# Two group-normalised attention layers with relative positions, residuals and LoRA

A Trainium2 kernel in raw Bass, and a series of changes to it. Each change is traced through the code, then its result is given.

The kernel runs two attention layers over 256 tokens of 192 channels, with one instruction stream per engine and semaphores written by hand. The sync queue loads inputs and weights; the vector engine makes the group statistics, the normalised input `xn`, the low halves of split values and the row maxima; gpsimd builds constants, inverse deviations and split maxima; the scalar engine copies results out of PSUM and takes exponentials. The tensor engine issues all products into the eight banks of `ps`, and many banks serve several purposes in turn. Each producer raises a semaphore on completion, and each consumer waits for a fixed count or for one computed from the layer, chunk, head or pair. The same waits keep a bank from being rewritten before its earlier contents have been read.

## The inputs

The reference program's inputs, by name, type and shape:

~~~text
x: float32 [1, 16, 16, 192]
L0_conv_wq: float32 [192, 192]
L0_conv_bq: float32 [192]
L0_conv_wk: float32 [192, 192]
L0_conv_bk: float32 [192]
L0_conv_wv: float32 [192, 192]
L0_conv_bv: float32 [192]
L0_conv_wo: float32 [192, 192]
L0_conv_bo: float32 [192]
L0_conv_rel_pos_h: float32 [31, 16]
L0_conv_rel_pos_w: float32 [31, 16]
L1_conv_W_qkv: float32 [576, 192]
L1_conv_b_qkv: float32 [576]
L1_conv_A_q: float32 [4, 192]
L1_conv_B_q: float32 [192, 4]
L1_conv_A_v: float32 [4, 192]
L1_conv_B_v: float32 [192, 4]
L1_conv_rel_h: float32 [31, 16]
L1_conv_rel_w: float32 [31, 16]
L1_conv_W_proj: float32 [192, 192]
L1_conv_b_proj: float32 [192]
~~~

## The kernel

This version passes the check below.

~~~python
from contextlib import ExitStack
import concourse.bass as bass
from concourse import mybir
F32 = mybir.dt.float32
F32R = mybir.dt.float32r
ALU = mybir.AluOpType
ACT = mybir.ActivationFunctionType
AX = mybir.AxisListType
LAYERS = 2
P = 128
HW = 16
T = HW * HW
TT = T // P
C = 192
CH = 96
NC = C // CH
NH = 12
D = C // NH
G4 = 4
NG = NH // G4
PAIRS = NH // 2
GROUP = C // 32
R = 2 * HW - 1
RANK = 4
EPS = 1e-5
SCALE = [float(D) ** 0.5, float(D) ** -0.5]
LORA_SCALE = 1.0 / RANK
VW = 32
def attention_layers(nc, x, w_in0, w_out0, w_in1, w_out1, lora, rel, out):
    ctx = ExitStack()
    with ctx:
        def sb(name, shape, dt=F32):
            return ctx.enter_context(nc.sbuf_tensor(name, shape, dt))
        def sem(name):
            return ctx.enter_context(nc.semaphore(name))
        ident = sb("ident", [P, P])
        ident_r = sb("ident_r", [P, P], F32R)
        busy = sb("busy", [P, P], mybir.dt.bfloat16)
        group = sb("group", [CH, CH])
        member = sb("member", [CH, GROUP])
        warm = sb("warm", [1, 1])
        pow_exp = sb("pow_exp", [CH, NC])
        onehot = sb("onehot", [P, HW, HW])
        head_mask = sb("head_mask", [P, G4])
        pick_q = sb("pick_q", [P, G4, 64], F32R)
        pick_k = sb("pick_k", [P, G4, 64], F32R)
        pick_rh = sb("pick_rh", [P, G4, 64], F32R)
        pick_rl = sb("pick_rl", [P, G4, 64], F32R)
        ones4_raw = sb("ones4_raw", [P, 2, P])
        ones4 = sb("ones4", [P, 2, P], F32R)
        win = [sb(f"win{l}", [CH + 1, NC, 3 * C]) for l in range(LAYERS)]
        wout = [sb(f"wout{l}", [P, 2, C]) for l in range(LAYERS)]
        lora_ab = sb("lora_ab", [RANK, 4, C])
        rel_raw = sb("rel_raw", [P, LAYERS, 2 * R])
        rel_hi = sb("rel_hi", [P, LAYERS, 2 * R], F32R)
        rel_lo = sb("rel_lo", [P, LAYERS, 2 * R], F32R)
        table = [sb(f"table{l}", [P, 2, 2, R, G4], F32R) for l in range(LAYERS)]
        xt = [sb(f"xt{l}", [CH, NC, T]) for l in range(LAYERS)]
        stats = sb("stats", [CH, LAYERS, NC, 6])
        spread = sb("spread", [CH, NC, GROUP, 6])
        eps_records = sb("eps_records", [CH, NC, GROUP, 6])
        mv = sb("mv", [CH, LAYERS, NC, 2])
        rstd = sb("rstd", [CH, LAYERS, NC])
        xn = sb("xn", [CH + 1, NC, T])
        zq = sb("zq", [P, NG, T], F32R)
        zk = sb("zk", [P, NG, T], F32R)
        va = sb("va", [P, TT, NH, VW])
        rr_hi = sb("rr_hi", [P, NG, T], F32R)
        rr_lo = sb("rr_lo", [P, NG, T], F32R)
        qs = sb("qs", [P, NH, T], F32R)
        ks = sb("ks", [P, NH, T], F32R)
        nm = sb("nm", [P, PAIRS, 2, TT])
        nmhl = sb("nmhl", [P, PAIRS, TT, 2, 2], F32R)
        nmt = sb("nmt", [P, PAIRS, T], F32R)
        pt = sb("pt", [P, PAIRS, 2, TT, T])
        ot = sb("ot", [P, NG, T])
        rinv = sb("rinv", [P, NG, TT, G4])
        on = sb("on", [P, TT, C])
        ont = sb("ont", [P, 2, T])
        res = sb("res", [P, TT, C])
        ps = ctx.enter_context(nc.psum_tensor("ps", [P, 8, 512], F32))
        ld_x, ld_rel, ld_lora, stored = (sem(n) for n in ("ld_x", "ld_rel", "ld_lora", "stored"))
        ld_win = [sem(f"ld_win{l}") for l in range(LAYERS)]
        ld_wout = [sem(f"ld_wout{l}") for l in range(LAYERS)]
        zeroed, made_ident, made_group, made_ones4, made_ones, made_va = (sem(n) for n in (
            "zeroed", "made_ident", "made_group", "made_ones4", "made_ones", "made_va"))
        made_member, made_mask, made_pick = (sem(n) for n in ("made_member", "made_mask", "made_pick"))
        pick_zero, made_keys, made_ident_r, made_busy = (sem(n) for n in (
            "pick_zero", "made_keys", "made_ident_r", "made_busy"))
        (gn_ps, qk_ps, v_ps, rel_ps, k_ps, q_ps, r_ps, s_ps, st_ps, nmt_ps, o_ps, oq_ps, ont_ps,
         y_ps, lora_ps) = (sem(n) for n in (
            "gn_ps", "qk_ps", "v_ps", "rel_ps", "k_ps", "q_ps", "r_ps", "s_ps", "st_ps", "nmt_ps",
            "o_ps", "oq_ps", "ont_ps", "y_ps", "lora_ps"))
        (warmed, xt_sb, relhi_sb, z_hi, rr_hi_sb, moved_act, nmt_sb, p_sb, ont_sb,
         ot_act, res_act) = (sem(n) for n in (
            "warmed", "xt_sb", "relhi_sb", "z_hi", "rr_hi_sb", "moved_act", "nmt_sb", "p_sb",
            "ont_sb", "ot_act", "res_act"))
        (rello_sb, tab_sb, bn, spread_sb, mv_sb, xn_sb, z_lo, v_sb, rr_lo_sb, moved_dve,
         max_sb, nm_hi, nm_lo, ot_sb, ri_sb, on_sb, wl_sb, res_dve) = (sem(n) for n in (
            "rello_sb", "tab_sb", "bn", "spread_sb", "mv_sb", "xn_sb", "z_lo", "v_sb",
            "rr_lo_sb", "moved_dve", "max_sb", "nm_hi", "nm_lo", "ot_sb", "ri_sb", "on_sb",
            "wl_sb", "res_dve"))
        rstd_sb = sem("rstd_sb")
        nmt_zero = sem("nmt_zero")
        X_BANK = [3, 4]
        GN_BANK = 6
        V_BANK = [3, 0]
        REL_BANK = 4
        K_BANK, Q_BANK, R_BANK = [0, 1, 2], [3, 5, 2], [4, 6, 7]
        S_BANK = [0, 1]
        ST_BANK = [3, 5]
        O_BANK, NM_BANK = [2, 2, 1], 7
        ONT_BANK = [7, 2]
        Y_BANK = 3
        LORA_BANK = [0, 7]
        ACT_MOVES = [("k", 0, 0), ("k", 1, 0), ("k", 1, 1), ("k", 2, 0), ("k", 2, 1),
                     ("q", 0, 0), ("r", 0, 0), ("q", 1, 0), ("q", 1, 1), ("r", 1, 0), ("r", 1, 1),
                     ("r", 2, 0), ("r", 2, 1), ("q", 2, 0), ("q", 2, 1)]
        DVE_MOVES = [("k", 0, 1), ("q", 0, 1), ("r", 0, 1)]
        BUSY_WITH_MAXIMA = [8, 5]
        BUSY_AT_START = 33
        BUSY_BEFORE_RECORDS, BUSY_BEFORE_QK = [0, 8], [18, 2]
        ON_ROWS = [P, C - P]
        out_tokens = out.rearrange("b h w c -> (b h w) c").rearrange("(t p) c -> p t c", p=P)
        block = ctx.enter_context(nc.Block())
        @block.sync
        def _(sp):
            sp.dma_start(xt[0][:, :, :], x.rearrange("(k p) t -> p k t", p=CH)).then_inc(ld_x, 16)
            for l, (w_in, w_out) in enumerate(((w_in0, w_out0), (w_in1, w_out1))):
                for ic in range(NC):
                    sp.dma_start(win[l][0:CH, ic, :], w_in[ic * CH:(ic + 1) * CH, :]).then_inc(ld_win[l], 16)
                sp.dma_start(win[l][CH:CH + 1, 0, :], w_in[C:C + 1, :]).then_inc(ld_win[l], 16)
                if l == 0:
                    sp.dma_start(rel_raw[:, :, :], rel).then_inc(ld_rel, 16)
                    sp.dma_start(lora_ab[:, :, :], lora).then_inc(ld_lora, 16)
                sp.dma_start(wout[l][:, 0, :], w_out[0:P, :]).then_inc(ld_wout[l], 16)
                sp.dma_start(wout[l][0:C - P, 1, :], w_out[P:C, :]).then_inc(ld_wout[l], 16)
                sp.dma_start(wout[l][C - P:C - P + 1, 1, :], w_out[C:C + 1, :]).then_inc(ld_wout[l], 16)
            sp.wait_ge(res_act, 1)
            sp.wait_ge(res_dve, 1)
            sp.dma_start(out_tokens, res[:, :, :]).then_inc(stored, 16)
            sp.wait_ge(stored, 16)
        def rel_src(which, half):
            v = ps[0:64, REL_BANK + 2 * which + half, 0:8 * NG * HW]
            if which == 0:
                return v.rearrange("p (h g w) -> p g h w", g=NG, w=HW)
            return v.rearrange("p (w g h) -> p g h w", g=NG, h=HW)
        def rel_dst(tile, which, half):
            v = tile[64 * which:64 * which + 64, :, :].rearrange("p g (h w) -> p g h w", w=HW)
            return v[:, :, 8 * half:8 * half + 8, :] if which == 0 else v[:, :, :, 8 * half:8 * half + 8]
        def chunk_rows(which, g):
            m = 64 * (g + NG * which)
            return ps[m % P:m % P + 64, m // P, 0:T]
        def move_args(l, move):
            kind, g, odd = move
            bank, tile, r, done = {"k": (K_BANK, ks, 0, k_ps), "q": (Q_BANK, qs, 0, q_ps),
                                   "r": (R_BANK, qs, 64, r_ps)}[kind]
            return (tile[r:r + 64, G4 * g + odd:G4 * g + odd + 3:2, :],
                    ps[64 * odd:64 * odd + 64, bank[g], :].rearrange("p (u t) -> p u t", t=T),
                    done, NG * l + g + 1)
        @block.gpsimd
        def _(pool):
            def inverse_deviation(l):
                pool.wait_ge(mv_sb, NC * l + NC)
                pool.tensor_tensor(rstd[:, l, :], mv[:, l, :, 1], pow_exp[:, :],
                                   ALU.pow).then_inc(rstd_sb, 1)
            pool.memset(ident[:, :], 0.0).then_inc(zeroed, 1)
            pool.wait_ge(zeroed, 1)
            pool.affine_select(out=ident[:, :], in_=ident[:, :], compare_op=ALU.not_equal, fill=1.0,
                               base=0, pattern=[[-1, P]], channel_multiplier=1).then_inc(made_ident, 1)
            pool.memset(group[:, :], 1.0).then_inc(zeroed, 1)
            pool.wait_ge(zeroed, 2)
            gv = group[:, :].rearrange("p (g k) -> p g k", k=GROUP)
            pool.affine_select(out=gv, in_=gv, compare_op=ALU.is_ge, fill=0.0, base=0,
                               pattern=[[-GROUP, CH // GROUP], [0, GROUP]],
                               channel_multiplier=1).then_inc(zeroed, 1)
            pool.wait_ge(zeroed, 3)
            pool.affine_select(out=gv, in_=gv, compare_op=ALU.is_ge, fill=0.0, base=GROUP - 1,
                               pattern=[[GROUP, CH // GROUP], [0, GROUP]],
                               channel_multiplier=-1).then_inc(made_group, 1)
            pool.memset(pow_exp[:, :], -0.5).then_inc(zeroed, 1)
            pool.memset(onehot[:, :, :], 0.0).then_inc(zeroed, 1)
            for n, steps in enumerate(([-1, 0], [0, -1], [-1, 0], [0, -1])):
                pool.wait_ge(zeroed, 5 + n)
                pool.affine_select(out=onehot[:, :, :], in_=onehot[:, :, :], compare_op=ALU.not_equal,
                                   fill=1.0, base=-(64 + D * n), pattern=[[s_, HW] for s_ in steps],
                                   channel_multiplier=1).then_inc(zeroed, 1)
            inverse_deviation(0)
            pool.wait_ge(xn_sb, NC)
            pool.memset(va[:, :, :, D:VW], 0.0).then_inc(zeroed, 1)
            pool.memset(ones4_raw[:, :, :], 1.0).then_inc(zeroed, 1)
            pool.wait_ge(zeroed, 11)
            pool.memset(va[:, :, :, D:D + 1], 1.0).then_inc(made_va, 1)
            pool.affine_select(out=ones4_raw[:, :, :], in_=ones4_raw[:, :, :],
                               compare_op=ALU.is_ge, fill=0.0, base=0, pattern=[[-2, 2], [0, P]],
                               channel_multiplier=1).then_inc(zeroed, 1)
            pool.wait_ge(zeroed, 12)
            pool.affine_select(out=ones4[:, :, :], in_=ones4_raw[:, :, :],
                               compare_op=ALU.is_ge, fill=0.0, base=1, pattern=[[2, 2], [0, P]],
                               channel_multiplier=-1).then_inc(made_ones4, 1)
            pool.memset(nmt[:, :, :].bitcast(F32), 0.0).then_inc(nmt_zero, 1)
            def split_maxima(l, p):
                by_tile = nm[:, p, :, :].rearrange("p a t -> p t a")
                pool.wait_ge(max_sb, NH * l + 2 * p + 2)
                pool.tensor_copy(nmhl[:, p, :, :, 0], by_tile).then_inc(nm_hi, 1)
                pool.wait_ge(nm_hi, PAIRS * l + p + 1)
                pool.tensor_tensor(nmhl[:, p, :, :, 1], by_tile, nmhl[:, p, :, :, 0].bitcast(F32),
                                   ALU.subtract).then_inc(nm_lo, 1)
            for p in range(PAIRS):
                split_maxima(0, p)
            inverse_deviation(1)
            for p in range(PAIRS):
                split_maxima(1, p)
        @block.scalar
        def _(act):
            def copy(dst, src, scale=1.0):
                return act.activation(dst, src, ACT.Copy, scale=scale)
            def layer_input():
                for ic in range(NC):
                    act.wait_ge(bn, NC + ic + 1)
                    copy(xt[1][:, ic, :], ps[0:CH, X_BANK[ic], 0:T]).then_inc(xt_sb, 1)
            act.activation(warm[:, :], nc.const_aps.scalar_like(0.0, warm[:, :]), ACT.Exp).then_inc(warmed, 1)
            act.wait_ge(made_ident, 1)
            by_head = ident[:, :].rearrange("p (s j c) -> p j s c", s=2, j=G4)
            by_pos = ident[:, :].rearrange("p (k j) -> p j k", j=G4)
            copy(ident_r[:, :], ident[:, :]).then_inc(made_ident_r, 1)
            for n in range(2):
                copy(pick_k[:, :, :].rearrange("p j (s r c) -> p r j s c", s=2, r=2)[:, n],
                     by_head).then_inc(made_pick, 1)
            act.wait_ge(ld_rel, 16)
            for l in range(LAYERS):
                copy(rel_hi[:, l, :], rel_raw[:, l, :], scale=1.0 / SCALE[l]).then_inc(relhi_sb, 1)
            for n in range(2):
                copy(pick_q[:, :, :].rearrange("p j (r s c) -> p r j s c", s=2, r=2)[:, n],
                     by_head).then_inc(made_pick, 1)
            copy(pick_rh[:, :, 0:32], by_pos).then_inc(made_pick, 1)
            copy(pick_rl[:, :, 32:64], by_pos).then_inc(made_pick, 1)
            def key_onehots(n):
                act.wait_ge(zeroed, 9)
                copy(ks[64:P, 3 * n:3 * n + 3, :], onehot[64:P, :, :].rearrange("p a b -> p (a b)")
                     .unsqueeze(1).to_broadcast([64, 3, T])).then_inc(made_keys, 1)
            def move(l, n):
                dst, src, done, count = move_args(l, ACT_MOVES[n])
                act.wait_ge(done, count)
                copy(dst, src).then_inc(moved_act, 1)
            def max_rows(l, p):
                if l == 0 and p == 0:
                    act.wait_ge(nmt_zero, 1)
                act.wait_ge(nmt_ps, PAIRS * l + p + 1)
                copy(nmt[0:4, p, :], ps[0:4, NM_BANK, 0:T]).then_inc(nmt_sb, 1)
            def probabilities(l, p):
                act.wait_ge(st_ps, PAIRS * l + p + 1)
                act.activation(pt[:, p, :, :, :].rearrange("p a k t -> p a (k t)"),
                               ps[:, ST_BANK[p % 2]:ST_BANK[p % 2] + 2, :], ACT.Exp,
                               scale=SCALE[l]).then_inc(p_sb, 1)
            for l in range(LAYERS):
                if l == 0:
                    for n in range(3):
                        key_onehots(n)
                else:
                    layer_input()
                for which in range(2):
                    for g in range(NG):
                        act.wait_ge(qk_ps, 3 * l + (64 * (g + NG * which)) // P + 1)
                        copy((zq, zk)[which][0:64, g, :], chunk_rows(which, g)).then_inc(z_hi, 1)
                    if l == 0 and which == 1:
                        key_onehots(3)
                for which in range(2):
                    for half in range(2):
                        act.wait_ge(rel_ps, 4 * l + 2 * which + half + 1)
                        copy(rel_dst(rr_hi, which, half), rel_src(which, half)).then_inc(rr_hi_sb, 1)
                    if which == 0:
                        for n in range(3):
                            move(l, n)
                for n in range(3, 13):
                    move(l, n)
                max_rows(l, 0)
                for n in range(13, 15):
                    move(l, n)
                for p in range(PAIRS):
                    probabilities(l, p)
                    if p == 0:
                        max_rows(l, 1)
                    if p + 2 < PAIRS:
                        max_rows(l, p + 2)
                act.wait_ge(o_ps, NG * l + 3)
                copy(ot[:, 2, :], ps[:, O_BANK[2], 0:T]).then_inc(ot_act, 1)
                for kc in range(2):
                    act.wait_ge(ont_ps, 2 * l + kc + 1)
                    copy(ont[0:ON_ROWS[kc], kc, :],
                         ps[0:ON_ROWS[kc], ONT_BANK[kc], 0:T]).then_inc(ont_sb, 1)
            act.wait_ge(y_ps, NC + 1)
            copy(res[:, 0, :], ps[:, Y_BANK, 0:C]).then_inc(res_act, 1)
        @block.vector
        def _(dve):
            dve.memset(busy[:, :], 0.0).then_inc(made_busy, 1)
            dve.memset(xn[CH:CH + 1, 0, :], 1.0).then_inc(made_ones, 1)
            dve.memset(ont[C - P:C - P + 1, 1, :], 1.0).then_inc(made_ones, 1)
            dve.memset(pick_rh[:, :, 32:64].bitcast(F32), 0.0).then_inc(pick_zero, 1)
            dve.memset(pick_rl[:, :, 0:32].bitcast(F32), 0.0).then_inc(pick_zero, 1)
            dve.wait_ge(made_ident, 1)
            dve.tensor_reduce(head_mask[:, :], ident[:, :].rearrange("p (s j c) -> p j s c", s=2, j=G4),
                              AX.XY, ALU.add).then_inc(made_mask, 1)
            dve.tensor_reduce(member[:, :], ident[0:CH, 0:CH].rearrange("p (g k) -> p k g", k=GROUP),
                              AX.X, ALU.add).then_inc(made_member, 1)
            dve.memset(eps_records[:, :, :, :], 0.0).then_inc(made_member, 1)
            dve.wait_ge(made_member, 2)
            dve.tensor_scalar(eps_records[:, :, :, 2:6:3],
                              member[:, :].unsqueeze(1).unsqueeze(3).to_broadcast([CH, NC, GROUP, 2]),
                              EPS * T / 2, None, ALU.mult).then_inc(made_member, 1)
            def move(l, n):
                dst, src, done, count = move_args(l, DVE_MOVES[n])
                dve.wait_ge(done, count)
                dve.tensor_copy(dst, src).then_inc(moved_dve, 1)
            def normalise(l, g):
                dve.wait_ge(oq_ps, NG * l + g + 1)
                q = ps[:, O_BANK[g], T:2 * T].rearrange("p (t j d) -> p t j d", t=TT, j=G4)
                dve.reciprocal(rinv[:, g, :, :], q[:, :, :, D]).then_inc(ri_sb, 1)
                dve.wait_ge(ri_sb, NG * l + g + 1)
                dve.tensor_tensor(
                    on[:, :, 64 * g:64 * g + 64].rearrange("p t (j d) -> p t j d", d=D), q[:, :, :, 0:D],
                    rinv[:, g, :, :].unsqueeze(3).to_broadcast([P, TT, G4, D]), ALU.mult).then_inc(on_sb, 1)
            def maxima(l, p):
                for a in range(2):
                    dve.wait_ge(s_ps, NH * l + 2 * p + a + 1)
                    dve.tensor_reduce(nm[:, p, a, :], ps[:, S_BANK[a], :].rearrange("p (t k) -> p t k", k=T),
                                      AX.X, ALU.max, negate=True).then_inc(max_sb, 1)
            def out_columns(l, g):
                dve.wait_ge(o_ps, NG * l + g + 1)
                dve.tensor_copy(ot[:, g, :], ps[:, O_BANK[g], 0:T]).then_inc(ot_sb, 1)
            def values(l, t):
                dve.wait_ge(v_ps, TT * l + t + 1)
                dve.tensor_copy(va[:, t, :, 0:D], ps[:, V_BANK[t], 0:C].rearrange("p (h d) -> p h d", d=D)
                                ).then_inc(v_sb, 1)
            def lora(s):
                dve.wait_ge(ld_win[1], 48)
                dve.wait_ge(lora_ps, s + 1)
                cols = win[1][0:CH, :, 2 * s * C:(2 * s + 1) * C]
                dve.scalar_tensor_tensor(
                    out=cols, in0=ps[0:CH, LORA_BANK[s], 0:2 * C].rearrange("p (k n) -> p k n", k=NC),
                    scalar=LORA_SCALE, in1=cols, op0=ALU.mult, op1=ALU.add).then_inc(wl_sb, 1)
            for l in range(LAYERS):
                for ic in range(NC):
                    if l == 0:
                        dve.wait_ge(ld_x, 16)
                        source = xt[0][:, ic, :]
                    else:
                        dve.wait_ge(y_ps, ic + 1)
                        source = ps[0:CH, X_BANK[ic], 0:T]
                    dve.bn_stats(stats[:, l, ic, :], source).then_inc(bn, 1)
                dve.wait_ge(bn, NC * l + NC)
                dve.tensor_tensor(spread[:, :, :, :],
                                  stats[:, l, :, :].unsqueeze(2).to_broadcast([CH, NC, GROUP, 6]),
                                  member[:, :].unsqueeze(1).unsqueeze(3).to_broadcast([CH, NC, GROUP, 6]),
                                  ALU.mult).then_inc(spread_sb, 1)
                dve.wait_ge(gn_ps, l + 1)
                for ic in range(NC):
                    dve.bn_aggr(mv[:, l, ic, :], ps[0:CH, GN_BANK, 6 * GROUP * ic:6 * GROUP * (ic + 1)]
                                ).then_inc(mv_sb, 1)
                dve.wait_ge(mv_sb, NC * l + NC)
                if l == 1:
                    lora(0)
                    dve.wait_ge(xt_sb, NC)
                dve.wait_ge(rstd_sb, l + 1)
                for ic in range(NC):
                    dve.tensor_scalar(xn[0:CH, ic, :], xt[l][:, ic, :], mv[:, l, ic, 0:1],
                                      rstd[:, l, ic:ic + 1], ALU.subtract, ALU.mult).then_inc(xn_sb, 1)
                if l == 1:
                    lora(1)
                if l == 0:
                    dve.wait_ge(relhi_sb, LAYERS)
                    for k in range(LAYERS):
                        dve.scalar_tensor_tensor(out=rel_lo[:, k, :], in0=rel_raw[:, k, :],
                                                 scalar=1.0 / SCALE[k], in1=rel_hi[:, k, :].bitcast(F32),
                                                 op0=ALU.mult, op1=ALU.subtract).then_inc(rello_sb, 1)
                    dve.wait_ge(made_mask, 1)
                    for k in range(LAYERS):
                        dve.wait_ge(rello_sb, k + 1)
                        for part, half in enumerate((rel_hi, rel_lo)):
                            dve.tensor_tensor(
                                table[k][:, part, :, :, :].rearrange("p s r j -> p (s r) j"),
                                half[:, k, :].bitcast(F32).unsqueeze(2).to_broadcast([P, 2 * R, G4]),
                                head_mask[:, :].unsqueeze(1).to_broadcast([P, 2 * R, G4]),
                                ALU.mult).then_inc(tab_sb, 1)
                for which in range(2):
                    for g in range(NG):
                        z = (zq, zk)[which]
                        dve.wait_ge(z_hi, 6 * l + NG * which + g + 1)
                        dve.tensor_tensor(z[64:P, g, :], chunk_rows(which, g), z[0:64, g, :].bitcast(F32),
                                          ALU.subtract).then_inc(z_lo, 1)
                values(l, 0)
                for which in range(2):
                    for half in range(2):
                        n = 4 * l + 2 * which + half + 1
                        dve.wait_ge(rr_hi_sb, n)
                        dve.tensor_tensor(rel_dst(rr_lo, which, half), rel_src(which, half),
                                          rel_dst(rr_hi, which, half).bitcast(F32),
                                          ALU.subtract).then_inc(rr_lo_sb, 1)
                    if which == 0:
                        move(l, 0)
                move(l, 1)
                values(l, 1)
                move(l, 2)
                for p in range(PAIRS):
                    maxima(l, p)
                out_columns(l, 0)
                normalise(l, 0)
                out_columns(l, 1)
                normalise(l, 1)
                normalise(l, 2)
            dve.wait_ge(y_ps, NC + 2)
            dve.tensor_copy(res[:, 1, :], ps[:, Y_BANK + 1, 0:C]).then_inc(res_dve, 1)
        @block.tensor
        def _(pe):
            mm = pe.matmul
            def keep_busy(n, bank=5):
                for _ in range(n):
                    mm(ps[:, bank, 0:P], busy[:, :], busy[:, :], start=True, stop=True)
            pe.wait_ge(made_busy, 1)
            keep_busy(BUSY_AT_START)
            def group_records(l):
                records = ps[0:CH, GN_BANK, 0:NC * GROUP * 6]
                pe.wait_ge(made_group, 1)
                pe.wait_ge(made_member, 3)
                mm(records, group[:, :], eps_records[:, :, :, :].rearrange("p i k s -> p (i k s)"),
                   start=True, stop=False)
                pe.wait_ge(spread_sb, l + 1)
                mm(records, group[:, :], spread[:, :, :, :].rearrange("p i k s -> p (i k s)"),
                   start=False, stop=True).then_inc(gn_ps, 1)
            def moved(l, *moves):
                for engine_moves, signal in ((ACT_MOVES, moved_act), (DVE_MOVES, moved_dve)):
                    last = max((engine_moves.index(m) + 1 for m in moves if m in engine_moves), default=0)
                    if last:
                        pe.wait_ge(signal, len(engine_moves) * l + last)
            def both(kind, g):
                return (kind, g, 0), (kind, g, 1)
            def key_rows(l, g):
                if g == 0:
                    pe.wait_ge(made_pick, 2)
                    pe.wait_ge(z_lo, 6 * l + 6)
                for u in range(2):
                    last = mm(ps[:, K_BANK[g], u * T:(u + 1) * T],
                              pick_k[:, 2 * u:2 * u + 2, :].rearrange("p j n -> p (j n)"), zk[:, g, :],
                              start=True, stop=True)
                last.then_inc(k_ps, 1)
            def query_rows(l, g):
                if g == 0:
                    pe.wait_ge(made_pick, 6)
                    pe.wait_ge(v_sb, TT * l + 1)
                elif g == 1:
                    pe.wait_ge(rr_lo_sb, 4 * l + 4)
                else:
                    moved(l, *both("k", 2))
                for u in range(2):
                    last = mm(ps[:, Q_BANK[g], u * T:(u + 1) * T],
                              pick_q[:, 2 * u:2 * u + 2, :].rearrange("p j n -> p (j n)"), zq[:, g, :],
                              start=True, stop=True)
                last.then_inc(q_ps, 1)
            def relative_rows(l, g):
                pe.wait_ge(pick_zero, 2)
                if g > 0:
                    pe.wait_ge(rr_lo_sb, 4 * l + 4)
                else:
                    pe.wait_ge(rr_lo_sb, 4 * l + 1)
                for part, (pick, rr, split) in enumerate(((pick_rh, rr_hi, rr_hi_sb), (pick_rl, rr_lo, rr_lo_sb))):
                    pe.wait_ge(split, 4 * l + 4)
                    for u in range(2):
                        last = mm(ps[:, R_BANK[g], u * T:(u + 1) * T],
                                  pick[:, 2 * u:2 * u + 2, :].rearrange("p j n -> p (j n)"), rr[:, g, :],
                                  start=(part == 0 and u == 0), stop=(part == 1), skip_group_check=True)
                last.then_inc(r_ps, 1)
            def scores(l, p, heads=(0, 1)):
                if p == 0 and 0 in heads:
                    pe.wait_ge(made_keys, 4)
                    moved(l, *(m for g in range(NG) for m in both("k", g)))
                    pe.wait_ge(v_sb, TT * l + 2)
                moved(l, *both("q", p // 2), *both("r", p // 2))
                for a in heads:
                    if p >= 1:
                        pe.wait_ge(max_sb, NH * l + 2 * p + a - 1)
                    for t in range(TT):
                        last = mm(ps[:, S_BANK[a], t * T:(t + 1) * T],
                                  qs[:, 2 * p + a, t * P:(t + 1) * P], ks[:, 2 * p + a, :],
                                  start=True, stop=True)
                    last.then_inc(s_ps, 1)
            def scores_t(l, p):
                if p == 0:
                    moved(l, *both("q", 0), *both("r", 0))
                elif p == 1:
                    moved(l, *both("q", 1), *both("r", 1))
                else:
                    pe.wait_ge(p_sb, PAIRS * l + p - 1)
                for a in range(2):
                    for t in range(TT):
                        mm(ps[:, ST_BANK[p % 2] + a, t * T:(t + 1) * T],
                           ks[:, 2 * p + a, t * P:(t + 1) * P], qs[:, 2 * p + a, :],
                           start=(t == 0), stop=False, skip_group_check=True)
            def turn_max(l, p):
                if p == 0:
                    pe.wait_ge(made_ident_r, 1)
                    moved(l, *both("r", 2))
                else:
                    pe.wait_ge(nmt_sb, PAIRS * l + p)
                pe.wait_ge(nm_lo, PAIRS * l + p + 1)
                for t in range(TT):
                    last = mm(ps[0:4, NM_BANK, t * P:(t + 1) * P],
                              nmhl[:, p, t, :, :].rearrange("p a s -> p (a s)"), ident_r[:, :],
                              start=True, stop=True)
                last.then_inc(nmt_ps, 1)
            def add_max(l, p):
                if l == 0 and p == 0:
                    pe.wait_ge(made_ones4, 1)
                pe.wait_ge(nmt_sb, PAIRS * l + p + 1)
                for a in range(2):
                    last = mm(ps[:, ST_BANK[p % 2] + a, :].rearrange("k (t q) -> k t q", q=T), ones4[:, a, :],
                              nmt[:, p, :].unsqueeze(1).to_broadcast([P, TT, T]),
                              start=False, stop=True, skip_group_check=True)
                last.then_inc(st_ps, 1)
            def probs_v(l, g):
                if g == 0:
                    moved(l, *both("q", 2))
                    pe.wait_ge(v_sb, TT * l + 2)
                    pe.wait_ge(made_va, 1)
                elif g == 1:
                    pe.wait_ge(on_sb, NG * l + 1)
                else:
                    pe.wait_ge(max_sb, NH * l + NH)
                pe.wait_ge(p_sb, PAIRS * l + 2 * g + 2)
                for t in range(TT):
                    for j in range(G4):
                        last = mm(ps[32 * j:32 * j + 32, O_BANK[g], 0:T], va[:, t, G4 * g + j, :],
                                  pt[:, 2 * g + j // 2, j % 2, t, :], start=(t == 0), stop=(t == TT - 1))
                last.then_inc(o_ps, 1)
            def turn_out(l, g):
                if g < 2:
                    pe.wait_ge(ot_sb, 2 * l + g + 1)
                else:
                    pe.wait_ge(ot_act, l + 1)
                for t in range(TT):
                    last = pe.transpose(ps[:, O_BANK[g], T + t * P:T + (t + 1) * P],
                                        ot[:, g, t * P:(t + 1) * P], ident[:, :])
                last.then_inc(oq_ps, 1)
            def turn_on(l, kc):
                pe.wait_ge(on_sb, NG * l + 2 + kc)
                for t in range(TT):
                    last = pe.transpose(ps[0:ON_ROWS[kc], ONT_BANK[kc], t * P:(t + 1) * P],
                                        on[:, t, kc * P:kc * P + ON_ROWS[kc]], ident[:, :])
                last.then_inc(ont_ps, 1)
            def residual(l, m):
                pe.wait_ge(p_sb, PAIRS * l + PAIRS - 1)
                if l == 0:
                    mm(ps[0:CH, Y_BANK + m, 0:T], ident[0:CH, 0:CH], xt[0][:, m, :], start=True,
                       stop=False, skip_group_check=True)
                else:
                    pe.wait_ge(xt_sb, NC)
                    for ic in range(NC):
                        mm(ps[:, Y_BANK + m, ic * CH:(ic + 1) * CH], xt[1][:, ic, m * P:(m + 1) * P],
                           ident[0:CH, 0:CH], start=(ic == 0), stop=False, is_transpose=True,
                           skip_group_check=True)
            def output_product(l, kc, m):
                k = ON_ROWS[kc] + kc
                if l == 0:
                    return mm(ps[0:CH, Y_BANK + m, 0:T], wout[0][0:k, kc, m * CH:(m + 1) * CH],
                              ont[0:k, kc, :], start=False, stop=(kc == 1), skip_group_check=True)
                return mm(ps[:, Y_BANK + m, 0:C], ont[0:k, kc, m * P:(m + 1) * P],
                          wout[1][0:k, kc, :], start=False, stop=(kc == 1), skip_group_check=True)
            def lora_columns(s):
                pe.wait_ge(ld_lora, 16)
                for ic in range(NC):
                    last = mm(ps[0:CH, LORA_BANK[s], ic * C:(ic + 1) * C],
                              lora_ab[:, s, ic * CH:(ic + 1) * CH], lora_ab[:, 2 + s, :],
                              start=True, stop=True)
                last.then_inc(lora_ps, 1)
            def values(l, t):
                if t == 1:
                    moved(l, *both("k", 0))
                for ic in range(NC):
                    rows = CH + 1 - ic
                    last = mm(ps[:, V_BANK[t], 0:C], xn[0:rows, ic, t * P:(t + 1) * P],
                              win[l][0:rows, ic, 2 * C:3 * C], start=(ic == 0), stop=(ic == 1))
                last.then_inc(v_ps, 1)
            for l in range(LAYERS):
                keep_busy(BUSY_BEFORE_RECORDS[l])
                group_records(l)
                if l == 1:
                    lora_columns(0)
                    lora_columns(1)
                keep_busy(BUSY_BEFORE_QK[l])
                pe.wait_ge(xn_sb, 2 * l + 1)
                pe.wait_ge(made_ones, 2)
                pe.wait_ge(ld_win[l], 48)
                if l == 1:
                    pe.wait_ge(wl_sb, 1)
                for ic, m in ((0, 0), (0, 1), (1, 0), (1, 1), (0, 2), (1, 2)):
                    if (ic, m) == (1, 0):
                        pe.wait_ge(xn_sb, 2 * l + 2)
                    rows = CH + 1 - ic
                    last = mm(ps[:, m, 0:T], win[l][0:rows, ic, m * P:(m + 1) * P], xn[0:rows, ic, :],
                              start=(ic == 0), stop=(ic == 1))
                    if ic == 1:
                        last.then_inc(qk_ps, 1)
                if l == 1:
                    pe.wait_ge(wl_sb, 2)
                values(l, 0)
                if l == 0:
                    pe.wait_ge(tab_sb, 4)
                pe.wait_ge(z_lo, 6 * l + NG)
                for which in range(2):
                    for i in range(HW):
                        if which == 0:
                            moving = zq[:, :, i * HW:(i + 1) * HW]
                        else:
                            moving = zq[:, :, :].rearrange("p g (h w) -> p g h w", w=HW)[:, :, :, i]
                        b, c = REL_BANK + 2 * which + i // 8, (i % 8) * NG * HW
                        for part in range(2):
                            last = mm(ps[0:64, b, c:c + NG * HW],
                                      table[l][:, part, which, HW - 1 - i:2 * HW - 1 - i, :].rearrange(
                                          "p r j -> p (r j)"), moving, start=(part == 0), stop=(part == 1))
                        if i % 8 == 7:
                            last.then_inc(rel_ps, 1)
                    if which == 0:
                        key_rows(l, 0)
                        key_rows(l, 1)
                key_rows(l, 2)
                query_rows(l, 0)
                values(l, 1)
                relative_rows(l, 0)
                query_rows(l, 1)
                relative_rows(l, 1)
                relative_rows(l, 2)
                query_rows(l, 2)
                scores(l, 0)
                scores_t(l, 0)
                scores(l, 1)
                scores_t(l, 1)
                turn_max(l, 0)
                scores(l, 2)
                add_max(l, 0)
                turn_max(l, 1)
                moved(l, *both("q", 2))
                keep_busy(BUSY_WITH_MAXIMA[0], bank=O_BANK[0])
                for p in range(PAIRS):
                    if 0 < p and p + 1 < PAIRS:
                        scores_t(l, p + 1)
                    if p + 3 < PAIRS:
                        scores(l, p + 3)
                    if p == 0:
                        keep_busy(BUSY_WITH_MAXIMA[1], bank=O_BANK[0])
                    if p + 2 < PAIRS:
                        turn_max(l, p + 2)
                    if p + 1 < PAIRS:
                        add_max(l, p + 1)
                    if p in (2, 4):
                        probs_v(l, p // 2 - 1)
                    if p in (3, 5):
                        turn_out(l, (p - 3) // 2)
                probs_v(l, 2)
                residual(l, 0)
                turn_out(l, 2)
                turn_on(l, 0)
                residual(l, 1)
                turn_on(l, 1)
                pe.wait_ge(ld_wout[l], 48)
                pe.wait_ge(ont_sb, 2 * l + 1)
                for m in range(2):
                    output_product(l, 0, m)
                pe.wait_ge(ont_sb, 2 * l + 2)
                for m in range(2):
                    output_product(l, 1, m).then_inc(y_ps, 1)
def kernel(**inputs):
    import numpy as _np
    import concourse.bacc as _bacc
    from concourse import mybir as _mybir
    from concourse.bass_utils import run_bass_kernel_spmd as _run
    nc = _bacc.Bacc("TRN2", target_bir_lowering=False, num_devices=1)
    w = {name: _np.asarray(a) for name, a in inputs.items()}
    def with_bias(row, weights, bias):
        return _np.insert(weights, row, bias, axis=0)
    def columns(rel):
        return _np.tile(rel[::-1].T, (P // D, 1))
    packed = {
        "x": w["x"].reshape(T, C).T,
        "w_in0": with_bias(C, _np.concatenate([w[f"L0_conv_w{n}"] for n in "qkv"], axis=1),
                           _np.concatenate([w[f"L0_conv_b{n}"] for n in "qkv"])),
        "w_out0": with_bias(C, w["L0_conv_wo"], w["L0_conv_bo"]),
        "w_in1": with_bias(C, w["L1_conv_W_qkv"].T, w["L1_conv_b_qkv"]),
        "w_out1": with_bias(C, w["L1_conv_W_proj"].T, w["L1_conv_b_proj"]),
        "lora": _np.stack([w["L1_conv_A_q"], w["L1_conv_A_v"], w["L1_conv_B_q"].T, w["L1_conv_B_v"].T], axis=1),
        "rel": _np.concatenate([columns(w[n]) for n in ("L0_conv_rel_pos_h", "L0_conv_rel_pos_w",
                                                        "L1_conv_rel_h", "L1_conv_rel_w")], axis=1)
        .reshape(P, LAYERS, 2 * R),
    }
    arrays, args = {}, []
    for name, a in packed.items():
        a = _np.ascontiguousarray(a)
        arrays[f"in_{name}_dram"] = a
        args.append(nc.dram_tensor(f"in_{name}_dram", a.shape, _mybir.dt.from_np(a.dtype), kind="ExternalInput").ap())
    args.append(nc.dram_tensor("out_0_dram", (1, HW, HW, C), F32, kind="ExternalOutput").ap())
    attention_layers(nc, *args)
    r = _run(nc, [arrays], core_ids=[0])
    return r.results[0]["out_0_dram"]
~~~

## The check

Each version is built for the chip and then run in the instruction-level simulator with its race detector on. The run must end, and the outputs must be finite and agree with the reference within bounds. A version can fail by a data race (a PSUM bank conflict among them), a semaphore race, a deadlock, NaN or inf, wrong values, a read of memory that it has not written, or a refusal by the build. The simulator fills memory that was never written with NaN and refuses most reads of bytes that still belong to an earlier tile.

## Change 1, to the kernel above

~~~diff
--- before.py
+++ after.py
@@ -51,6 +51,7 @@
         win = [sb(f"win{l}", [CH + 1, NC, 3 * C]) for l in range(LAYERS)]
         wout = [sb(f"wout{l}", [P, 2, C]) for l in range(LAYERS)]
         lora_ab = sb("lora_ab", [RANK, 4, C])
+        lora_rows = sb("lora_rows", [P, 4, C])
         rel_raw = sb("rel_raw", [P, LAYERS, 2 * R])
         rel_hi = sb("rel_hi", [P, LAYERS, 2 * R], F32R)
         rel_lo = sb("rel_lo", [P, LAYERS, 2 * R], F32R)
@@ -101,7 +102,7 @@
             "rr_lo_sb", "moved_dve", "max_sb", "nm_hi", "nm_lo", "ot_sb", "ri_sb", "on_sb",
             "wl_sb", "res_dve"))
         rstd_sb = sem("rstd_sb")
-        nmt_zero = sem("nmt_zero")
+        nmt_zero, lora_zero, lora_sb = sem("nmt_zero"), sem("lora_zero"), sem("lora_sb")
         X_BANK = [3, 4]
         GN_BANK = 6
         V_BANK = [3, 0]
@@ -199,6 +200,11 @@
                                compare_op=ALU.is_ge, fill=0.0, base=1, pattern=[[2, 2], [0, P]],
                                channel_multiplier=-1).then_inc(made_ones4, 1)
             pool.memset(nmt[:, :, :].bitcast(F32), 0.0).then_inc(nmt_zero, 1)
+            pool.memset(lora_rows[:, :, :], 0.0).then_inc(lora_zero, 1)
+            pool.wait_ge(lora_zero, 1)
+            pool.wait_ge(ld_lora, 16)
+            pool.tensor_copy(lora_rows[0:RANK, :, :], lora_ab[:, :, :]).then_inc(lora_sb, 1)
+            pool.wait_ge(lora_sb, 1)
             def split_maxima(l, p):
                 by_tile = nm[:, p, :, :].rearrange("p a t -> p t a")
                 pool.wait_ge(max_sb, NH * l + 2 * p + 2)
@@ -565,10 +571,10 @@
                 return mm(ps[:, Y_BANK + m, 0:C], ont[0:k, kc, m * P:(m + 1) * P],
                           wout[1][0:k, kc, :], start=False, stop=(kc == 1), skip_group_check=True)
             def lora_columns(s):
-                pe.wait_ge(ld_lora, 16)
+                pe.wait_ge(lora_sb, 1)
                 for ic in range(NC):
                     last = mm(ps[0:CH, LORA_BANK[s], ic * C:(ic + 1) * C],
-                              lora_ab[:, s, ic * CH:(ic + 1) * CH], lora_ab[:, 2 + s, :],
+                              lora_rows[:, s, ic * CH:(ic + 1) * CH], lora_rows[:, 2 + s, :],
                               start=True, stop=True)
                 last.then_inc(lora_ps, 1)
             def values(l, t):
~~~

The change has the gpsimd block zero `lora_rows` and copy `lora_ab` into its first `RANK` rows, and `lora_columns` now multiplies from all `P` rows. Two things are to be checked: whether `lora_sb` at 1 implies that both the memset and the copy into `lora_rows` have finished, and whether the added gpsimd waits are all met without work that comes after them.

The fill is a memset over all 128 rows, which raises `lora_zero`, and a copy into rows 0 to 3, which raises `lora_sb`. Between them stands `pool.wait_ge(lora_zero, 1)`, so the memset has completed before the copy starts and its zeros cannot land on copied data. `pool.wait_ge(ld_lora, 16)` adds the full count of the one DMA into `lora_ab`. A count of 1 on `lora_sb` is thus the end of both writes. Rows 4 to 127 are zero in both operands, so the 128-row sums equal the sums over `RANK` rows.

`lora_zero` is raised by the memset just ahead of its wait, and `lora_sb` by the copy just ahead of its wait. `ld_lora` comes from a sync DMA issued before that queue's first wait, `sp.wait_ge(res_act, 1)`. gpsimd reaches these lines after `pool.wait_ge(xn_sb, NC)`, a layer-0 count, and `lora_columns` is called only in layer 1. No added wait depends on anything behind it.

Verdict: it passes the check.

Result: the version passed the check.

## Change 2, on top of change 1

~~~diff
--- before.py
+++ after.py
@@ -80,7 +80,8 @@
         ont = sb("ont", [P, 2, T])
         res = sb("res", [P, TT, C])
         ps = ctx.enter_context(nc.psum_tensor("ps", [P, 8, 512], F32))
-        ld_x, ld_rel, ld_lora, stored = (sem(n) for n in ("ld_x", "ld_rel", "ld_lora", "stored"))
+        ld_rel, ld_lora, stored = (sem(n) for n in ("ld_rel", "ld_lora", "stored"))
+        ld_x = [sem(f"ld_x{ic}") for ic in range(NC)]
         ld_win = [sem(f"ld_win{l}") for l in range(LAYERS)]
         ld_wout = [sem(f"ld_wout{l}") for l in range(LAYERS)]
         zeroed, made_ident, made_group, made_ones4, made_ones, made_va = (sem(n) for n in (
@@ -104,7 +105,7 @@
         rstd_sb = sem("rstd_sb")
         nmt_zero, lora_zero, lora_sb = sem("nmt_zero"), sem("lora_zero"), sem("lora_sb")
         X_BANK = [3, 4]
-        GN_BANK = 6
+        GN_BANK = [6, 1]
         V_BANK = [3, 0]
         REL_BANK = 4
         K_BANK, Q_BANK, R_BANK = [0, 1, 2], [3, 5, 2], [4, 6, 7]
@@ -120,13 +121,14 @@
         DVE_MOVES = [("k", 0, 1), ("q", 0, 1), ("r", 0, 1)]
         BUSY_WITH_MAXIMA = [8, 5]
         BUSY_AT_START = 33
-        BUSY_BEFORE_RECORDS, BUSY_BEFORE_QK = [0, 8], [18, 2]
+        BUSY_BEFORE_RECORDS, BUSY_BEFORE_QK = [0, 0], [14, 2]
         ON_ROWS = [P, C - P]
         out_tokens = out.rearrange("b h w c -> (b h w) c").rearrange("(t p) c -> p t c", p=P)
         block = ctx.enter_context(nc.Block())
         @block.sync
         def _(sp):
-            sp.dma_start(xt[0][:, :, :], x.rearrange("(k p) t -> p k t", p=CH)).then_inc(ld_x, 16)
+            for ic in range(NC):
+                sp.dma_start(xt[0][:, ic, :], x[ic * CH:(ic + 1) * CH, :]).then_inc(ld_x[ic], 16)
             for l, (w_in, w_out) in enumerate(((w_in0, w_out0), (w_in1, w_out1))):
                 for ic in range(NC):
                     sp.dma_start(win[l][0:CH, ic, :], w_in[ic * CH:(ic + 1) * CH, :]).then_inc(ld_win[l], 16)
@@ -162,9 +164,10 @@
         @block.gpsimd
         def _(pool):
             def inverse_deviation(l):
-                pool.wait_ge(mv_sb, NC * l + NC)
-                pool.tensor_tensor(rstd[:, l, :], mv[:, l, :, 1], pow_exp[:, :],
-                                   ALU.pow).then_inc(rstd_sb, 1)
+                for ic in range(NC):
+                    pool.wait_ge(mv_sb, NC * l + ic + 1)
+                    pool.tensor_tensor(rstd[:, l, ic:ic + 1], mv[:, l, ic, 1:2], pow_exp[:, ic:ic + 1],
+                                       ALU.pow).then_inc(rstd_sb, 1)
             pool.memset(ident[:, :], 0.0).then_inc(zeroed, 1)
             pool.wait_ge(zeroed, 1)
             pool.affine_select(out=ident[:, :], in_=ident[:, :], compare_op=ALU.not_equal, fill=1.0,
@@ -348,27 +351,28 @@
             for l in range(LAYERS):
                 for ic in range(NC):
                     if l == 0:
-                        dve.wait_ge(ld_x, 16)
+                        dve.wait_ge(ld_x[ic], 16)
                         source = xt[0][:, ic, :]
                     else:
                         dve.wait_ge(y_ps, ic + 1)
                         source = ps[0:CH, X_BANK[ic], 0:T]
                     dve.bn_stats(stats[:, l, ic, :], source).then_inc(bn, 1)
-                dve.wait_ge(bn, NC * l + NC)
-                dve.tensor_tensor(spread[:, :, :, :],
-                                  stats[:, l, :, :].unsqueeze(2).to_broadcast([CH, NC, GROUP, 6]),
-                                  member[:, :].unsqueeze(1).unsqueeze(3).to_broadcast([CH, NC, GROUP, 6]),
-                                  ALU.mult).then_inc(spread_sb, 1)
-                dve.wait_ge(gn_ps, l + 1)
-                for ic in range(NC):
-                    dve.bn_aggr(mv[:, l, ic, :], ps[0:CH, GN_BANK, 6 * GROUP * ic:6 * GROUP * (ic + 1)]
-                                ).then_inc(mv_sb, 1)
+                    if l == 0 and ic == 0:
+                        dve.wait_ge(made_member, 1)
+                    dve.wait_ge(bn, NC * l + ic + 1)
+                    dve.tensor_tensor(spread[:, ic, :, :],
+                                      stats[:, l, ic, :].unsqueeze(1).to_broadcast([CH, GROUP, 6]),
+                                      member[:, :].unsqueeze(2).to_broadcast([CH, GROUP, 6]),
+                                      ALU.mult).then_inc(spread_sb, 1)
+                for ic in range(NC):
+                    dve.wait_ge(gn_ps, NC * l + ic + 1)
+                    dve.bn_aggr(mv[:, l, ic, :], ps[0:CH, GN_BANK[ic], 0:6 * GROUP]).then_inc(mv_sb, 1)
                 dve.wait_ge(mv_sb, NC * l + NC)
                 if l == 1:
                     lora(0)
                     dve.wait_ge(xt_sb, NC)
-                dve.wait_ge(rstd_sb, l + 1)
-                for ic in range(NC):
+                for ic in range(NC):
+                    dve.wait_ge(rstd_sb, NC * l + ic + 1)
                     dve.tensor_scalar(xn[0:CH, ic, :], xt[l][:, ic, :], mv[:, l, ic, 0:1],
                                       rstd[:, l, ic:ic + 1], ALU.subtract, ALU.mult).then_inc(xn_sb, 1)
                 if l == 1:
@@ -425,14 +429,15 @@
             pe.wait_ge(made_busy, 1)
             keep_busy(BUSY_AT_START)
             def group_records(l):
-                records = ps[0:CH, GN_BANK, 0:NC * GROUP * 6]
                 pe.wait_ge(made_group, 1)
                 pe.wait_ge(made_member, 3)
-                mm(records, group[:, :], eps_records[:, :, :, :].rearrange("p i k s -> p (i k s)"),
-                   start=True, stop=False)
-                pe.wait_ge(spread_sb, l + 1)
-                mm(records, group[:, :], spread[:, :, :, :].rearrange("p i k s -> p (i k s)"),
-                   start=False, stop=True).then_inc(gn_ps, 1)
+                for ic in range(NC):
+                    records = ps[0:CH, GN_BANK[ic], 0:GROUP * 6]
+                    mm(records, group[:, :], eps_records[:, ic, :, :].rearrange("p k s -> p (k s)"),
+                       start=True, stop=False)
+                    pe.wait_ge(spread_sb, NC * l + ic + 1)
+                    mm(records, group[:, :], spread[:, ic, :, :].rearrange("p k s -> p (k s)"),
+                       start=False, stop=True).then_inc(gn_ps, 1)
             def moved(l, *moves):
                 for engine_moves, signal in ((ACT_MOVES, moved_act), (DVE_MOVES, moved_dve)):
                     last = max((engine_moves.index(m) + 1 for m in moves if m in engine_moves), default=0)
@@ -587,9 +592,10 @@
                 last.then_inc(v_ps, 1)
             for l in range(LAYERS):
                 keep_busy(BUSY_BEFORE_RECORDS[l])
+                if l == 1:
+                    lora_columns(0)
                 group_records(l)
                 if l == 1:
-                    lora_columns(0)
                     lora_columns(1)
                 keep_busy(BUSY_BEFORE_QK[l])
                 pe.wait_ge(xn_sb, 2 * l + 1)
~~~

The change splits the loading of `x` and the normalisation statistics by channel chunk, gives each chunk its own `GN_BANK` entry, shortens busy work and moves `lora_columns(0)` before `group_records`. Two things are to be checked: whether all earlier reads of bank 1 have finished when `group_records(1)` writes it, and whether the waits on `spread_sb`, `gn_ps` and `rstd_sb` match their per-chunk increments.

Bank 1 last serves layer 0 as `S_BANK[1]` and `O_BANK[2]`. `probs_v(0, 2)` writes it after `max_sb` is 12, when all score reads are done. The scalar copy into `ot` then reads columns 0 to 255, and its `ot_act` gates `turn_out(0, 2)`. `normalise(0, 2)` reads columns 256 to 511, and its `on_sb` of 3 gates `turn_on(0, 1)`. Both waits precede `group_records(1)` on the tensor queue, so bank 1 is free. The same `max_sb` wait frees bank 0 for the earlier `lora_columns(0)`. In turn, the projections overwrite bank 1 only after `xn_sb`, which follows both `bn_aggr` reads through `mv_sb`.

Per layer, `spread_sb`, `gn_ps`, `mv_sb` and `rstd_sb` each rise by two, once per chunk. Their per-chunk waits are `NC * l + ic + 1`: 1 and 2, then 3 and 4. Chunk 0 is aggregated from bank 6 while chunk 1's records go to bank 1. Each `ld_x[ic]` belongs to one DMA and is awaited at its full 16.

Verdict: it passes the check.

Result: the version passed the check.

## Change 3, on top of change 2

~~~diff
--- before.py
+++ after.py
@@ -429,15 +429,14 @@
             pe.wait_ge(made_busy, 1)
             keep_busy(BUSY_AT_START)
             def group_records(l):
+                records = ps[0:CH, GN_BANK, 0:NC * GROUP * 6]
                 pe.wait_ge(made_group, 1)
                 pe.wait_ge(made_member, 3)
-                for ic in range(NC):
-                    records = ps[0:CH, GN_BANK[ic], 0:GROUP * 6]
-                    mm(records, group[:, :], eps_records[:, ic, :, :].rearrange("p k s -> p (k s)"),
-                       start=True, stop=False)
-                    pe.wait_ge(spread_sb, NC * l + ic + 1)
-                    mm(records, group[:, :], spread[:, ic, :, :].rearrange("p k s -> p (k s)"),
-                       start=False, stop=True).then_inc(gn_ps, 1)
+                mm(records, group[:, :], eps_records[:, :, :, :].rearrange("p i k s -> p (i k s)"),
+                   start=True, stop=False)
+                pe.wait_ge(spread_sb, l + 1)
+                mm(records, group[:, :], spread[:, :, :, :].rearrange("p i k s -> p (i k s)"),
+                   start=False, stop=True).then_inc(gn_ps, 1)
             def moved(l, *moves):
                 for engine_moves, signal in ((ACT_MOVES, moved_act), (DVE_MOVES, moved_dve)):
                     last = max((engine_moves.index(m) + 1 for m in moves if m in engine_moves), default=0)
~~~

The change returns `group_records` to one pair of matmuls over both chunks, with one wait on `spread_sb` and one increment of `gn_ps` per layer. Two things are to be checked: whether the increments of `gn_ps` reach every count that the vector block awaits before `bn_aggr`, and whether `GN_BANK` as defined is a valid index in the `records` slice of `ps`.

`gn_ps` is now raised by one matmul per layer and stands at 1 after `group_records(0)`. The vector block of the version it starts from is left alone and waits for `NC * l + ic + 1`, which is 1 and then 2 in layer 0. The second increment would come from `group_records(1)`, behind tensor work that needs `xn`, and `xn` is written after both `bn_aggr` instructions. The counts do not match, and a running kernel would stop there.

That fault needs a kernel that has been built. `GN_BANK` is `[6, 1]`. The vector block picks one entry with `GN_BANK[ic]`, so its lines go through. `records = ps[0:CH, GN_BANK, 0:NC * GROUP * 6]` puts the whole Python list in the bank position. An access pattern needs a starting offset with steps and counts, and a list in that position gives none. The line is evaluated at the first `group_records(l)` while the tensor block is being constructed, before anything executes, so the build refuses it.

Verdict: the build refuses it.

Result: the version was refused by the build.

~~~text
ValueError: Slice must be None, int, slice, DynSlice, or RuntimeValue
  line 710, in kernel: attention_layers(nc, *args)
  line 423, in attention_layers: @block.tensor
  line 596, in _: group_records(l)
  line 432, in group_records: records = ps[0:CH, GN_BANK, 0:NC * GROUP * 6]
~~~

## Change 4, on top of change 2

~~~diff
--- before.py
+++ after.py
@@ -80,8 +80,7 @@
         ont = sb("ont", [P, 2, T])
         res = sb("res", [P, TT, C])
         ps = ctx.enter_context(nc.psum_tensor("ps", [P, 8, 512], F32))
-        ld_rel, ld_lora, stored = (sem(n) for n in ("ld_rel", "ld_lora", "stored"))
-        ld_x = [sem(f"ld_x{ic}") for ic in range(NC)]
+        ld_x, ld_rel, ld_lora, stored = (sem(n) for n in ("ld_x", "ld_rel", "ld_lora", "stored"))
         ld_win = [sem(f"ld_win{l}") for l in range(LAYERS)]
         ld_wout = [sem(f"ld_wout{l}") for l in range(LAYERS)]
         zeroed, made_ident, made_group, made_ones4, made_ones, made_va = (sem(n) for n in (
@@ -128,7 +127,7 @@
         @block.sync
         def _(sp):
             for ic in range(NC):
-                sp.dma_start(xt[0][:, ic, :], x[ic * CH:(ic + 1) * CH, :]).then_inc(ld_x[ic], 16)
+                sp.dma_start(xt[0][:, ic, :], x[ic * CH:(ic + 1) * CH, :]).then_inc(ld_x, 16)
             for l, (w_in, w_out) in enumerate(((w_in0, w_out0), (w_in1, w_out1))):
                 for ic in range(NC):
                     sp.dma_start(win[l][0:CH, ic, :], w_in[ic * CH:(ic + 1) * CH, :]).then_inc(ld_win[l], 16)
@@ -351,7 +350,7 @@
             for l in range(LAYERS):
                 for ic in range(NC):
                     if l == 0:
-                        dve.wait_ge(ld_x[ic], 16)
+                        dve.wait_ge(ld_x, 16 * (ic + 1))
                         source = xt[0][:, ic, :]
                     else:
                         dve.wait_ge(y_ps, ic + 1)
~~~

The change replaces the per-chunk `ld_x` semaphores with one `ld_x` that both loads of `xt[0]` increment, and the vector block waits for 16 and then 32. Two things are to be checked: whether `ld_x` at 16 guarantees that chunk 0 of `xt[0]` has landed entirely, and whether every later reader of `xt[0]` is ordered behind `ld_x` at 32.

Both DMAs into `xt[0]` end in `.then_inc(ld_x, 16)`, and the sync block issues them with no wait between, so they are in flight together. The Trainium skill states in "DMA: Bandwidth & Descriptors" that a DMA's count comes from engines that finish independently, and that when two DMAs share a semaphore the later one's early counts can fill the earlier one's. With 12 counts from chunk 0 and 4 from chunk 1, `ld_x` reads 16 while part of chunk 0 is outstanding. `dve.wait_ge(ld_x, 16 * (ic + 1))` at `ic = 0` then passes, and `bn_stats` reads channels that have not landed.

At 32 both DMAs have delivered everything. That wait stands ahead of the second `bn_stats` and of the `xn` instructions in the vector queue, and `residual(0, m)` follows through `p_sb`, so the later readers are ordered. `ld_win[l]` also collects three DMAs, but it is awaited only at their sum, 48. The partial count of 16 identifies neither load: a semaphore race, harmful on a chip too.

Verdict: it fails with a semaphore race.

Result: the version failed with a semaphore race.

~~~text
SemaphoreRace: DVE (I-375) waits for semaphore $100 ld_x >= 16, which can be met by SP (I-52) (incremented it to 16) and also by SP (I-53) (incremented it to 32): on hardware the wait may pass after either.
~~~

## Change 5, on top of change 2

~~~diff
--- before.py
+++ after.py
@@ -576,10 +576,10 @@
                 return mm(ps[:, Y_BANK + m, 0:C], ont[0:k, kc, m * P:(m + 1) * P],
                           wout[1][0:k, kc, :], start=False, stop=(kc == 1), skip_group_check=True)
             def lora_columns(s):
-                pe.wait_ge(lora_sb, 1)
+                pe.wait_ge(ld_lora, 16)
                 for ic in range(NC):
                     last = mm(ps[0:CH, LORA_BANK[s], ic * C:(ic + 1) * C],
-                              lora_rows[:, s, ic * CH:(ic + 1) * CH], lora_rows[:, 2 + s, :],
+                              lora_ab[:, s, ic * CH:(ic + 1) * CH], lora_ab[:, 2 + s, :],
                               start=True, stop=True)
                 last.then_inc(lora_ps, 1)
             def values(l, t):
@@ -592,10 +592,9 @@
                 last.then_inc(v_ps, 1)
             for l in range(LAYERS):
                 keep_busy(BUSY_BEFORE_RECORDS[l])
+                group_records(l)
                 if l == 1:
                     lora_columns(0)
-                group_records(l)
-                if l == 1:
                     lora_columns(1)
                 keep_busy(BUSY_BEFORE_QK[l])
                 pe.wait_ge(xn_sb, 2 * l + 1)
~~~

The change makes `lora_columns` wait on `ld_lora` and read `lora_ab`, and issues `lora_columns(0)` after `group_records(1)` rather than before it. Two things are to be checked: whether `ld_lora` at 16 orders the load of `lora_ab` before the matmuls, and whether `group_records(1)` and the vector block's work ahead of `lora(0)` complete without the `lora_columns(0)` result.

One DMA names `ld_lora`, and it fills the whole of `lora_ab`, so a count of 16 is that DMA's full completion. `pe.wait_ge(ld_lora, 16)` stands ahead of the matmuls, and no line writes `lora_ab` after the load. The gpsimd copy into `lora_rows` still runs; it only reads `lora_ab`, and its waits on `lora_zero`, `ld_lora` and `lora_sb` are met by the memset, the load and the copy itself.

`group_records(1)` waits for `spread_sb` at 3 and 4. The vector block raises these after `bn_stats` on the `y_ps` results, ahead of `lora(0)`. The vector queue then waits for `gn_ps` at 3 and 4, runs both `bn_aggr` and waits for `mv_sb` at 4; none of this reads `lora_ps`. Only then does `lora(0)` wait for `lora_ps` at 1. By that point the tensor queue has passed `group_records(1)` and goes on to `lora_columns(0)` and `lora_columns(1)`, which give 1 and 2. Bank 0 is free for the first of them, since `probs_v(0, 2)` waited for `max_sb` at 12.

Verdict: it passes the check.

Result: the version passed the check.

## Change 6, on top of change 2

~~~diff
--- before.py
+++ after.py
@@ -164,10 +164,9 @@
         @block.gpsimd
         def _(pool):
             def inverse_deviation(l):
-                for ic in range(NC):
-                    pool.wait_ge(mv_sb, NC * l + ic + 1)
-                    pool.tensor_tensor(rstd[:, l, ic:ic + 1], mv[:, l, ic, 1:2], pow_exp[:, ic:ic + 1],
-                                       ALU.pow).then_inc(rstd_sb, 1)
+                pool.wait_ge(mv_sb, NC * l + NC)
+                pool.tensor_tensor(rstd[:, l, :], mv[:, l, :, 1], pow_exp[:, :],
+                                   ALU.pow).then_inc(rstd_sb, 1)
             pool.memset(ident[:, :], 0.0).then_inc(zeroed, 1)
             pool.wait_ge(zeroed, 1)
             pool.affine_select(out=ident[:, :], in_=ident[:, :], compare_op=ALU.not_equal, fill=1.0,
@@ -203,11 +202,6 @@
                                compare_op=ALU.is_ge, fill=0.0, base=1, pattern=[[2, 2], [0, P]],
                                channel_multiplier=-1).then_inc(made_ones4, 1)
             pool.memset(nmt[:, :, :].bitcast(F32), 0.0).then_inc(nmt_zero, 1)
-            pool.memset(lora_rows[:, :, :], 0.0).then_inc(lora_zero, 1)
-            pool.wait_ge(lora_zero, 1)
-            pool.wait_ge(ld_lora, 16)
-            pool.tensor_copy(lora_rows[0:RANK, :, :], lora_ab[:, :, :]).then_inc(lora_sb, 1)
-            pool.wait_ge(lora_sb, 1)
             def split_maxima(l, p):
                 by_tile = nm[:, p, :, :].rearrange("p a t -> p t a")
                 pool.wait_ge(max_sb, NH * l + 2 * p + 2)
~~~

The change makes `inverse_deviation` compute both columns of `rstd` in one instruction with one `rstd_sb` increment, and removes the gpsimd instructions that fill `lora_rows`. Two things are to be checked: whether `rstd_sb` reaches each count that the vector block awaits before writing `xn`, and whether `lora_rows` is written and `lora_sb` raised before `lora_columns` needs them.

`rstd_sb` rises once per call of `inverse_deviation`, so the layer-0 call takes it to 1. The vector block, unchanged from the version it starts from, waits for `NC * l + ic + 1`: 1 before chunk 0 of `xn` and 2 before chunk 1. Chunk 0 is written and `xn_sb` becomes 1. The next increment of `rstd_sb` lies in `inverse_deviation(1)`, and gpsimd stands well before it at `pool.wait_ge(xn_sb, NC)`, which needs 2. The missing `xn_sb` count is chunk 1 itself, so the vector engine waits for gpsimd and gpsimd for the vector engine.

The others stop behind them. The tensor queue issues products `(0, 0)` and `(0, 1)` and halts before `(1, 0)` for `xn_sb` at 2. `qk_ps` stays 0, and the scalar queue needs 1 for its first projection copy.

At the second place, `lora_rows` has lost its only writer and `lora_sb` its only increment, so `lora_columns` could never proceed. That wait is in layer 1; the circle over `rstd_sb` closes in layer 0 first.

Verdict: it deadlocks.

Result: the version deadlocked.

~~~text
DeadlockException: Deadlock detected!
simulate(): machine quiescent with 56 timeline(s) still parked — deadlock:
  core 0 I-105: parked on SemWait { wait: SyncWait { sync_type: semaphore, id: 153, ant_name: Some("xn_sb"), wait_mode: sem_ge_imm, wait_value: Some(2), wait_reg: None }, receive_overhead_ns: 35 }
  core 0 I-106: parked on DeviceAcquire { device: Engine { engine: Pool, component: WAIT_STAGE }, role: OTHER, parts: DeviceParts { mask: 65535, mode: 0 } }
  core 0 I-108: parked on DeviceAcquire { device: Engine { engine: Pool, component: WAIT_STAGE }, role: OTHER, parts: DeviceParts { mask: 65535, mode: 0 } }
  core 0 I-109: parked on DeviceAcquire { device: Engine { engine: Pool, component: WAIT_STAGE }, role: OTHER, parts: DeviceParts { mask: 65535, mode: 0 } }
[cut]
~~~
